# A change to a kernel

A Trainium2 kernel in raw Bass. Each change is traced through the code before it is run; then its result is given, and at the end why.

## The inputs

From the reference program:

~~~python
kernel_name = 'mk_perceiver_d1_seqx_r4_fdb3e6'
~~~

The reference program's inputs, by name, type and shape:

~~~text
x: float32 [2, 64, 1024]
ctx_4096: float32 [2, 1024, 1024]
mask_BxSxS2_ff0: float32 [2, 64, 1024]
L0_xattn_wq: float32 [1024, 4096]
L0_xattn_wk: float32 [1024, 1024]
L0_xattn_wv: float32 [1024, 1024]
L0_xattn_wo: float32 [4096, 1024]
L0_ffn_A: float32 [4, 16, 1024]
L0_ffn_B: float32 [4, 1024, 16]
L0_ffn_Wr: float32 [4, 1024]
~~~

## The kernel

This version passes the check below. Parts that the changes do not touch are left out, as marked.

~~~python
from contextlib import ExitStack
import numpy as np
import concourse.bass as bass
from concourse import mybir
ALU = mybir.AluOpType
ACT = mybir.ActivationFunctionType
F32 = mybir.dt.float32
F32R = mybir.dt.float32r
I32 = mybir.dt.int32
U32 = mybir.dt.uint32
P = 128
B, SQ, D = 2, 64, 1024
SK = 1024
HQ, HKV, DK = 32, 8, 128
G = HQ // HKV
T = B * SQ
CH = D // P
UW = 512
KB = SK // UW
STEPS = B * HKV
RING = 6
HALF = D // 2
LAGS = HALF // 2 + 2
SLOT = max(UW, 2 * LAGS)
F_COLS = CH * UW
E, R = 4, 16
LORA_SCALE = 16.0 / np.sqrt(16.0)
EPS = 1e-5
TOPK = 6
LOWEST = -3.0e38
WK_U, WV_U, W_U, CTX_U = 2, 2, 8, KB * CH
FIRST_WV = WK_U + CTX_U
FIRST_W = FIRST_WV + WV_U
FIRST_WK1 = FIRST_W + W_U
PRO_U = FIRST_WK1 + WK_U
STEP_U = W_U + WV_U + WK_U
# ... lines 37 to 40 left out
TAB_U = STEP15_U + W_U
INV_U = TAB_U + CH // 2
assert STEP_U % RING == 0
def wk0_unit(j):
    return 0 if j == 0 else 5
def ctx0_unit(i):
    return 1 + i if i < 4 else 2 + i
class Step:
    def __init__(self, s, at):
        self.s, self.slope = s, STEP_U
        if at < HKV - 1:
            self.first = PRO_U
        elif at == HKV - 1:
            self.first, self.slope = STEP7_U, 0
        elif at <= STEPS - 2:
            self.first = BASE1 - STEP_U * HKV
        else:
            self.first, self.slope = STEP15_U, 0
    def w(self, j):
        return Unit(self.first + j, self.slope, self.s)
    def wv(self, j):
        return self.w(W_U + j)
    def wk(self, j):
        return self.w(W_U + WV_U + j)
class Unit:
    def __init__(self, static, slope=0, s=0):
        self.static, self.slope, self.s = static, slope, s
        self.slot = static % RING
    def count(self, plus):
        return self.static + plus + (self.slope * self.s if self.slope else 0)
    def arrivals(self):
        return 16 * (self.static // RING + 1) + (16 * (self.slope // RING) * self.s if self.slope else 0)
def perceiver_kernel(nc, x, ctx_u, mask, wkv_u, wq_u, wo_u, tab_e, tab_o, tab_i, cos_k, sin_k, cos_q, sin_q,
                     ident_d, aw, bt, iota_d, out):
    with ExitStack() as stack:
        def sb(name, cols, dt=F32, rows=P):
            return stack.enter_context(nc.sbuf_tensor(name, [rows, cols], dt))
        def pb(name):
            return stack.enter_context(nc.psum_tensor(name, [P, 2 * UW], F32))
        def sem(name):
            return stack.enter_context(nc.semaphore(name))
# ... lines 82 to 86 left out
        k_hi, k_lo = sb("k_hi", SK, F32R), sb("k_lo", SK, F32R)
        v_hi, v_lo = sb("v_hi", SK, F32R), sb("v_lo", SK, F32R)
        soft = sb("soft", 2 * SK)
        pt_hi, pt_lo = sb("pt_hi", 2 * UW, F32R), sb("pt_lo", 2 * UW, F32R)
        cosk, sink = sb("cosk", SK), sb("sink", SK)
        cosq, sinq = sb("cosq", DK), sb("sinq", DK)
        maskt = sb("maskt", SK)
        q1 = sb("q1", HKV * G * SQ)
        o0 = sb("o0", HKV * G * SQ)
        q_hi, q_lo = sb("q_hi", G * SQ, F32R), sb("q_lo", G * SQ, F32R)
        o_hi, o_lo = sb("o_hi", G * T, F32R), sb("o_lo", G * T, F32R)
        xt_hi, xt_lo = sb("xt_hi", CH * T, F32R), sb("xt_lo", CH * T, F32R)
        krot, kswap = sb("krot", KB * UW), sb("kswap", UW)
        ident = sb("ident", P)
        ones = sb("ones", 2)
        st = sb("st", 144)
        top8, top_e = sb("top8", 8), sb("top_e", 8)
        flag_i = sb("flag_i", 2, I32)
        idx8, idx_e = sb("idx8", 8, U32), sb("idx_e", 8, U32)
        mx, nm, rs, ri = st[:, 0:4], st[:, 4:6], st[:, 6:8], st[:, 132:134]
        gap, near, top_neg, spare = st[:, 134:135], st[:, 135:136], st[:, 136:137], st[:, 137:138]
        lg, ex, sel, gs = st[:, 28:36], st[:, 36:40], st[:, 40:48], st[:, 48:52]
# ... lines 109 to 113 left out
        pk = pb("pk")
        pa = pb("pa")
        ps = pb("ps")
        py = pb("py")
# ... lines 118 to 122 left out
        ln_bn, ln_ag, ln_var, ln_rstd, ln_out = (sem(n) for n in ("ln_bn", "ln_ag", "ln_var", "ln_rstd", "ln_out"))
# ... lines 124 to 126 left out
        vproj, vt_raw, vtr, v_h, v_l = sem("vproj"), sem("vt_raw"), sem("vtr"), sem("v_h"), sem("v_l")
# ... lines 128 to 130 left out
        o_raw, o_h, o_l, w_used = sem("o_raw"), sem("o_h"), sem("o_l"), sem("w_used")
        fold, ab_ps, ab_h, ab_l, dft = sem("fold"), sem("ab_ps"), sem("ab_h"), sem("ab_l"), sem("dft")
        sq, sq_ps, sq_h, sq_l, idft = sem("sq"), sem("sq_ps"), sem("sq_h"), sem("sq_l"), sem("idft")
        even_out, lagged, topped, gapped, near_ps, flagged = (
            sem(n) for n in ("even_out", "lagged", "topped", "gapped", "near_ps", "flagged"))
        x2_done, h_ps, h_t, lora, lg_in, lg_top, g_exp, g_step, mid_ps, mid_t, delta, y_out = (
            sem(n) for n in ("x2_done", "h_ps", "h_t", "lora", "lg_in", "lg_top", "g_exp", "g_step", "mid_ps",
                             "mid_t", "delta", "y_out"))
        h_t1 = sem("h_t1")
        weighed, sqrt_set, exp_set, x1_copy = sem("weighed"), sem("sqrt_set"), sem("exp_set"), sem("x1_copy")
        gen, top_out = sem("gen"), sem("top_out")
        def raw_ap(u, cols=UW):
            return raw[:, u.slot * SLOT:u.slot * SLOT + cols]
        def ln_part(n):
            c = ln_cols[0 if n <= 2 else 1]
            return dict(bn=c[:, 0:12], ag=c[:, 12:14], rstd=c[:, 14:15], ve=c[:, 15:16], sd=c[:, 16:17],
                        rec=c[:, 17:18], nwt=c[:, 18:19])
        def blk(t, i, w=UW):
            return t[:, i * w:(i + 1) * w]
        block = stack.enter_context(nc.Block())
        @block.sync
        def _(sp):
            def load_unit(u, src, wait=True, cols=UW):
                if wait:
                    sp.wait_ge(unit_lo, u.count(1 - RING))
                sp.dma_start(raw_ap(u, cols), src).then_inc(raw_in[u.slot], 16)
            def load_pro(n, src):
                load_unit(Unit(n), src, wait=n >= RING)
            def load_wv(step, head):
                for i in range(WV_U):
                    load_unit(step.wv(i), wkv_u[head, WK_U + i])
            def load_wk(step, head):
                for i in range(WK_U):
                    load_unit(step.wk(i), wkv_u[head, i])
            def load_w(step, table, head):
                for j in range(W_U):
                    load_unit(step.w(j), table[head, j])
            def load_mask(b):
                for h in range(2):
                    sp.dma_start(maskt[h * SQ:(h + 1) * SQ, :], mask[b]).then_inc(mask_in, 16)
            load_pro(wk0_unit(0), wkv_u[0, 0])
            for i in range(4):
                load_pro(ctx0_unit(i), ctx_u[0, i])
            load_pro(wk0_unit(1), wkv_u[0, 1])
            for i in range(4, CTX_U):
                load_pro(ctx0_unit(i), ctx_u[0, i])
                if i == 12:
                    sp.dma_start(soft[:, 0:D], x).then_inc(x_in, 16)
                    sp.dma_start(ident[:, :], ident_d).then_inc(x_in, 16)
            for i in range(WV_U):
                load_pro(FIRST_WV + i, wkv_u[0, WK_U + i])
            sp.dma_start(cosk[:, :], cos_k).then_inc(tab_in, 16)
            sp.dma_start(sink[:, :], sin_k).then_inc(tab_in, 16)
            for i in range(W_U):
                load_pro(FIRST_W + i, wq_u[0, i])
# ... lines 186 to 219 left out
            for i in range(CH // 2):
                load_unit(Unit(INV_U + i), tab_i[i], cols=2 * LAGS)
            sp.wait_ge(k_rot, KB * STEPS)
            sp.dma_start(cosk[0:E * R, :], bt).then_inc(late_in, 16)
            sp.dma_start(sink[:, 0:CH * (E + E * R)], aw).then_inc(late_in, 16)
            sp.dma_start(iota4, iota_d).then_inc(late_in, 16)
            def store(n):
                for i in range(2):
                    sp.wait_ge(y_out, 2 * n + i - 1)
                    sp.dma_start(out[:, i * UW:(i + 1) * UW], blk(soft, i)).then_inc(out_done, 16)
            store(1)
            sp.wait_ge(flagged, 1)
            rows_near = sp.value_load(flag_i[0:1, 0:1], min_val=0, max_val=P)
            sp.wait_ge(out_done, 32)
            with sp.If(rows_near > 0):
                store(2)
                sp.wait_ge(out_done, 64)
        @block.gpsimd
        def _(pool):
            pool.wait_ge(vproj, KB * STEPS)
            for part, dst in enumerate((ctx_hi, ctx_lo)):
                pool.dma_start(dst[:, 0:F_COLS // 2], tab_e[part]).then_inc(even_in, 16)
        @block.tensor
        def _(pe):
            def product(acc, st_hi, st_lo, mv_hi, mv_lo, first, last):
                nc.tensor.matmul(acc, st_lo, mv_hi, start=first, stop=False)
                nc.tensor.matmul(acc, st_hi, mv_lo, start=False, stop=False)
                return nc.tensor.matmul(acc, st_hi, mv_hi, start=False, stop=last)
            def project(acc, hi, lo, b, chunks=range(CH), ctx_at=None):
                for c in chunks:
                    if ctx_at is not None:
                        pe.wait_ge(unit_lo, ctx_at(c) + 1)
                    mm = product(acc, blk(hi, c, P), blk(lo, c, P), blk(ctx_hi, b * CH + c),
                                 blk(ctx_lo, b * CH + c), c == 0, c == CH - 1)
                return mm
            def k_project(m, b, wk_ready=None, chunks=range(CH), ctx_at=None, again=True):
                if wk_ready is not None:
                    pe.wait_ge(unit_lo, wk_ready)
                if again and 0 in chunks:
                    pe.wait_ge(k_rot, KB * m + b - 1)
                mm = project(blk(pk, b), wk_hi, wk_lo, b, chunks, ctx_at)
                if CH - 1 in chunks:
                    mm.then_inc(kproj, 1)
            def v_project(m, b, wv_ready=None, chunks=range(CH), again=True):
                if wv_ready is not None:
                    pe.wait_ge(unit_lo, wv_ready)
                if again:
                    pe.wait_ge(pt_l, 4 * m + b - 1)
                mm = project(blk(pa, b), wv_hi, wv_lo, b, chunks)
                if CH - 1 in chunks:
                    mm.then_inc(vproj, 1)
            def v_transposes(m, b):
                pe.wait_ge(vt_raw, KB * m + b + 1)
                for c in range(4):
                    mm = nc.tensor.transpose(pa[:, b * UW + c * P:b * UW + (c + 1) * P],
                                             soft[:, b * UW + c * P:b * UW + (c + 1) * P], ident[:, :])
                mm.then_inc(vtr, 1)
            def q_project(m, unit_at, again=True):
                if again:
                    pe.wait_ge(masked, 4 * m)
                for c in range(CH):
                    pe.wait_ge(unit_lo, unit_at(c).count(1))
                    mm = product(blk(ps, 1), blk(xt_hi, c, P), blk(xt_lo, c, P), blk(w_hi, c), blk(w_lo, c),
                                 c == 0, c == CH - 1)
                mm.then_inc(qproj, 1)
            def q_transposes(m, again=True):
                pe.wait_ge(q_rot, m + 1)
                if again:
                    pe.wait_ge(o_raw, m)
                for h in range(G):
                    mm = nc.tensor.transpose(blk(ps, h, P), soft[:, SK + h * P:SK + (h + 1) * P], ident[:, :])
                mm.then_inc(qtr, 1)
            def scores(s, o_left=None, pause=None):
                pe.wait_ge(q_l, s + 1)
                if o_left is not None:
                    pe.wait_ge(*o_left)
                for i in range(4):
                    t, b = divmod(i, 2)
                    if t == 0:
                        pe.wait_ge(k_l, KB * s + b + 1)
                    else:
                        pe.wait_ge(masked, 4 * s + i - 1)
                    product(blk(ps, b), blk(q_hi, t, P), blk(q_lo, t, P), blk(k_hi, b), blk(k_lo, b),
                            True, True).then_inc(scored, 1)
                    if i == 0:
                        v_transposes(s, 1)
                    elif i == 1 and pause is not None:
                        pause()
            def turn(s, i):
                if i == 0:
                    pe.wait_ge(prob, 2 * s + 2)
                if i < 2:
                    pe.wait_ge(v_l, KB * s + i + 1)
                else:
                    pe.wait_ge(pt_l, 4 * s + i - 1)
                for c in range(2):
                    for t in range(2):
                        mm = nc.tensor.transpose(
                            pa[:, (i % 2) * UW + c * 256 + t * P:(i % 2) * UW + c * 256 + (t + 1) * P],
                            soft[:, t * SK + (2 * i + c) * P:t * SK + (2 * i + c + 1) * P], ident[:, :])
                mm.then_inc(ptr, 1)
            def weigh(s, i):
                pe.wait_ge(pt_l, 4 * s + i + 1)
                for c in range(2):
                    k, m = 2 * i + c, (i % 2) * UW + c * 256
                    mm = product(ps[:, 0:G * SQ], blk(v_hi, k, P), blk(v_lo, k, P), pt_hi[:, m:m + 256],
                                 pt_lo[:, m:m + 256], k == 0, k == CH - 1)
                mm.then_inc(pv, 1)
            def attend_and_k(s, wk_ready, ctx_at=(None, None)):
                scores(s, pause=lambda: k_project(s + 1, 0, wk_ready, chunks=(0,), ctx_at=ctx_at[0]))
# ... lines 330 to 340 left out
            def out_project(s, unit_at, final, js=range(W_U)):
                pe.wait_ge(o_l, s - HKV + 1)
                for j in js:
                    h, n = divmod(j, 2)
                    pe.wait_ge(unit_lo, unit_at(j).count(1))
                    mm = product(blk(py, n), blk(o_hi, h, T), blk(o_lo, h, T), blk(w_hi, j), blk(w_lo, j),
                                 False, final and h == G - 1)
                if W_U - 1 in js:
                    mm.then_inc(w_used, 1)
            for b in range(KB):
                k_project(0, b, ctx_at=lambda c, b=b: ctx0_unit(b * CH + c), again=False)
            v_project(0, 0, FIRST_WV + WV_U, again=False)
            pe.wait_ge(x_in, 32)
            for n in range(2):
                mm = nc.tensor.matmul(blk(py, n), ident[:, :], blk(soft, n), start=True, stop=False)
            mm.then_inc(seeded, 1)
            pe.wait_ge(ln_out, 1)
            for n in range(2):
                for c in range(4):
                    mm = nc.tensor.transpose(ps[:, n * UW + c * P:n * UW + (c + 1) * P],
                                             soft[:, D + n * UW + c * P:D + n * UW + (c + 1) * P], ident[:, :])
                mm.then_inc(xt_ps, 1)
            pe.wait_ge(xt_l, 2)
            q_project(0, lambda j: Unit(FIRST_W + j), again=False)
# ... lines 365 to 368 left out
            def step_0(s, at):
                step = Step(s, at)
                attend_and_k(s, step.w(0).count(0))
                q_project(s + 1, step.w)
                v_project(s + 1, 0, step.wv(1).count(1))
                q_transposes(s + 1)
                v_project(s + 1, 1)
                v_transposes(s + 1, 0)
# ... lines 377 to 384 left out
            v_transposes(s + 1, 0)
            def step_1(s, at, project_o=True):
                step = Step(s, at)
                attend_and_k(s, step.w(0).count(0))
                v_project(s + 1, 0, step.wv(1).count(1))
                if project_o:
                    out_project(s, step.w, final=False)
                v_project(s + 1, 1)
                v_transposes(s + 1, 0)
# ... lines 394 to 403 left out
            for i in range(4):
                weigh(s, i)
                if i < 2:
                    turn(s, i + 2)
            out_project(s, Step(s, s).w, final=True)
            def transposes(dst, src, done):
                for c in range(4):
                    mm = nc.tensor.transpose(blk(dst, c, P), blk(src, c, P), ident[:, :])
                mm.then_inc(done, 1)
            def transform(acc, part, hi, lo, at, w, done):
                for c in range(4):
                    j = 4 * part + c
                    k = at + j * w
                    mm = product(acc[:, 0:w], blk(hi, j, P), blk(lo, j, P), ctx_hi[:, k:k + w], ctx_lo[:, k:k + w],
                                 c == 0, c == 3)
                mm.then_inc(done, 1)
            def experts(n):
                W = E + E * R
                for c in range(CH):
                    if c % 4 == 0:
                        pe.wait_ge((h_t, h_t1)[c // 4], n)
                    mm = nc.tensor.matmul(ps[:, 0:W], blk(maskt, c, P), sink[:, c * W:(c + 1) * W],
                                          start=c == 0, stop=c == CH - 1)
                mm.then_inc(lora, 1)
            def experts_out(n):
                pe.wait_ge(g_step, 6 * n)
                nc.tensor.transpose(ps[0:E * R, UW:UW + P], kswap[:, 0:E * R], ident[:, :]).then_inc(mid_ps, 1)
                pe.wait_ge(mid_t, n)
                for h in range(2):
                    nc.tensor.matmul(blk(pa, h), kswap[0:E * R, 128:256], cosk[0:E * R, h * UW:(h + 1) * UW],
                                     start=True, stop=True).then_inc(delta, 1)
            pe.wait_ge(fold, 1)
            transposes(blk(pk, 1), blk(q1, 3), ab_ps)
            pe.wait_ge(ab_l, 1)
            pe.wait_ge(unit_lo, INV_U)
            transform(blk(pa, 1), 1, xt_hi, xt_lo, 0, UW, dft)
            pe.wait_ge(fold, 2)
            transposes(blk(pk, 0), blk(q1, 2), ab_ps)
            pe.wait_ge(ab_l, 2)
            pe.wait_ge(even_in, 32)
            transform(blk(pa, 0), 0, xt_hi, xt_lo, 0, UW, dft)
            pe.wait_ge(ln_out, 3)
            pe.wait_ge(sq, 2)
            for h in range(2):
                transposes(blk(pa, h), blk(soft, 2 + h), h_ps)
            transposes(blk(ps, 1), blk(o0, 1), sq_ps)
            transposes(blk(ps, 0), blk(o0, 0), sq_ps)
            pe.wait_ge(late_in, 48)
            pe.wait_ge(sq_l, 2)
            experts(1)
            pe.wait_ge(unit_lo, INV_U + CH // 2)
            for part in (1, 0):
                transform(blk(pk, part), part, k_hi, k_lo, F_COLS, LAGS, idft)
            experts_out(1)
            pe.wait_ge(gapped, 3)
            nc.tensor.matmul(pk[0:1, UW - 1:UW], near, ones[:, 0:1], start=True, stop=True).then_inc(near_ps, 1)
            pe.wait_ge(flagged, 1)
            rows_near = pe.value_load(flag_i[0:1, 0:1], min_val=0, max_val=P)
            with pe.If(rows_near > 0):
                pe.wait_ge(ln_out, 4)
                for h in range(2):
                    transposes(blk(pa, h), blk(soft, 2 + h), h_ps)
                experts(2)
                experts_out(2)
        @block.scalar
        def _(act):
            def unit(u, dst, free=None, cols=UW):
                if free is not None:
                    act.wait_ge(*free)
                act.wait_ge(raw_in[u.slot], u.arrivals())
                nc.scalar.copy(dst, raw_ap(u, cols)).then_inc(unit_hi, 1)
            def root(n):
                act.wait_ge(ln_var, n)
                c = ln_part(n)
                nc.scalar.activation(c["sd"], c["ve"], ACT.Sqrt).then_inc(ln_sd, 1)
            def k_his(m, again=True):
                for b in range(KB):
                    act.wait_ge(k_rot, KB * m + b + 1)
                    if again:
                        act.wait_ge(scored, 4 * m)
                    nc.scalar.copy(blk(k_hi, b), blk(krot, b)).then_inc(k_h, 1)
            def vt_copy(m, b):
                act.wait_ge(vproj, KB * m + b + 1)
                nc.scalar.copy(blk(soft, b), blk(pa, b)).then_inc(vt_raw, 1)
            def v_his(m, again=True):
                for b in range(KB):
                    act.wait_ge(vtr, KB * m + b + 1)
                    if again:
                        act.wait_ge(pv, 4 * m)
                    nc.scalar.copy(blk(v_hi, b), blk(pa, b)).then_inc(v_h, 1)
            def q_his_0(m, again=True):
                act.wait_ge(qtr, m + 1)
                if again:
                    act.wait_ge(scored, 4 * m)
                src = blk(ps, 0).rearrange("p (h b t) -> p b h t", h=G, b=B)
                nc.scalar.copy(q_hi.rearrange("p (h t) -> p h t", h=G), src[:, 0]).then_inc(q_h, 1)
                nc.scalar.copy(q1[:, bass.ds(m * (G * SQ), G * SQ)].rearrange("p (h t) -> p h t", h=G),
                               src[:, 1]).then_inc(q_h, 1)
            def q_his_1(m):
                act.wait_ge(scored, 4 * m)
                nc.scalar.copy(q_hi[:, :], q1[:, bass.ds((m - HKV) * (G * SQ), G * SQ)]).then_inc(q_h, 2)
            def softmax_exp(s):
                for t in range(2):
                    act.wait_ge(nmax, 2 * s + t + 1)
                    nc.scalar.activation(blk(soft, t, SK), blk(soft, t, SK), ACT.Exp, bias=nm[:, t:t + 1],
                                         scale=1.0, accum_out=rs[:, t:t + 1]).then_inc(expd, 1)
            def pt_his(s, turns, first=False):
                for i in turns:
                    act.wait_ge(ptr, 4 * s + i + 1)
                    if i >= 2 or not first:
                        act.wait_ge(pv, 4 * s + i - 1)
                    nc.scalar.copy(blk(pt_hi, i % 2), blk(pa, i % 2)).then_inc(pt_h, 1)
            def keep_o(s):
                act.wait_ge(pv, 4 * s + 4)
                nc.scalar.copy(o0[:, bass.ds(s * (G * SQ), G * SQ)], ps[:, 0:G * SQ]).then_inc(o_raw, 1)
            oh = o_hi.rearrange("p (h b t) -> p b h t", h=G, b=B)
            def o_hi_0(s, first=False):
                if not first:
                    act.wait_ge(w_used, s - HKV)
                nc.scalar.copy(oh[:, 0], o0[:, bass.ds((s - HKV) * (G * SQ), G * SQ)]
                               .rearrange("p (h t) -> p h t", h=G)).then_inc(o_h, 1)
            def o_hi_1(s):
                act.wait_ge(pv, 4 * s + 4)
                nc.scalar.copy(oh[:, 1], ps[:, 0:G * SQ].rearrange("p (h t) -> p h t", h=G)).then_inc(o_h, 1)
            def w_units(units, dst, free):
                for j, (u, at) in enumerate(units):
                    unit(u, blk(dst, at), free if j == 0 else None)
# ... lines 531 to 541 left out
            for n in range(2):
                act.wait_ge(xt_ps, n + 1)
                nc.scalar.copy(blk(xt_hi, n), blk(ps, n)).then_inc(xt_h, 1)
            for j in range(4, W_U):
                unit(Unit(FIRST_W + j), blk(w_hi, j))
# ... lines 547 to 554 left out
            def step_act(s, at, batch, w_free, first=False):
# ... lines 556 to 591 left out
                if at == HKV - 2:
                    w_units([(Unit(CTX1 + j), j) for j in range(CH)], ctx_hi, (vproj, KB * (s + 1) + 1))
                vt_copy(s + 1, 1)
            step_act(0, 0, 0, (qproj, 1))
            with act.Fori(1, HKV - 2) as s:
                step_act(s, 1, 0, (qproj, s + 1))
            step_act(HKV - 2, HKV - 2, 0, (qproj, HKV - 1))
            step_act(HKV - 1, HKV - 1, 0, (vproj, KB * HKV))
            step_act(HKV, HKV, 1, (qproj, HKV), True)
            with act.Fori(HKV + 1, STEPS - 2) as s:
                step_act(s, HKV + 1, 1, (w_used, s - HKV))
            step_act(STEPS - 2, STEPS - 2, 1, (w_used, HKV - 2))
            step_act(STEPS - 1, STEPS - 1, 1, (w_used, HKV - 1))
            nc.scalar.activation(spare, ones[:, 0:1], ACT.Sqrt).then_inc(sqrt_set, 1)
            for j in range(CH // 2):
                unit(Unit(TAB_U + j), blk(ctx_hi, CH // 2 + j))
            root(2)
            for n, part in enumerate((1, 0)):
                act.wait_ge(ab_ps, n + 1)
                nc.scalar.copy(blk(xt_hi, part), blk(pk, part)).then_inc(ab_h, 1)
            act.wait_ge(dft, 1)
            act.wait_ge(ln_rstd, 8)
            nc.scalar.activation(blk(o0, 1), blk(pa, 1), ACT.Square, scale=ln_part(2)["rstd"]).then_inc(sq, 1)
            root(3)
            for j in range(CH // 2):
                unit(Unit(INV_U + j), blk(ctx_hi[:, F_COLS:], j, 2 * LAGS), cols=2 * LAGS)
            act.wait_ge(dft, 2)
            nc.scalar.activation(blk(o0, 0), blk(pa, 0), ACT.Square).then_inc(sq, 1)
            act.wait_ge(h_ps, 1)
            nc.scalar.copy(blk(maskt, 0), blk(pa, 0)).then_inc(h_t, 1)
            for n, part in enumerate((1, 0)):
                act.wait_ge(sq_ps, n + 1)
                nc.scalar.copy(blk(k_hi, part), blk(ps, part)).then_inc(sq_h, 1)
            act.wait_ge(sqrt_set, 1)
            nc.scalar.activation(spare, ones[:, 0:1], ACT.Exp).then_inc(exp_set, 1)
            act.wait_ge(lg_top, 1)
            nc.scalar.activation(ex, lg[:, 0:E], ACT.Exp, bias=top_neg, scale=1.0).then_inc(g_exp, 1)
            act.wait_ge(idft, 2)
            nc.scalar.copy(krot[:, 0:LAGS], pk[:, 0:LAGS]).then_inc(even_out, 1)
            act.wait_ge(flagged, 1)
            rows_near = act.value_load(flag_i[0:1, 0:1], min_val=0, max_val=P)
            with act.If(rows_near > 0):
                nc.scalar.activation(e8, top8[:, :], ACT.Exp, bias=neg0, scale=1.0).then_inc(weighed, 1)
                root(4)
                act.wait_ge(h_ps, 3)
                nc.scalar.copy(blk(maskt, 0), blk(pa, 0)).then_inc(h_t, 1)
                act.wait_ge(lg_top, 2)
                nc.scalar.activation(ex, lg[:, 0:E], ACT.Exp, bias=top_neg, scale=1.0).then_inc(g_exp, 1)
        @block.vector
        def _(dve):
            def unit(u, hi, lo, at, first=0, cols=UW):
                dve.wait_ge(unit_hi, u.count(1))
                nc.vector.tensor_tensor(blk(lo[:, first:], at, cols), raw_ap(u, cols), blk(hi[:, first:], at, cols),
                                        ALU.subtract).then_inc(unit_lo, 1)
            def lo(dst_lo, src, hi, done, ready=None):
                if ready is not None:
                    dve.wait_ge(*ready)
                nc.vector.tensor_tensor(dst_lo, src, hi, ALU.subtract).then_inc(done, 1)
            def layer_norm(src, dst, n, meanwhile=None):
                c = ln_part(n)
                for h in range(2):
                    nc.vector.bn_stats(c["bn"][:, 6 * h:6 * h + 6], blk(src, h)).then_inc(ln_bn, 1)
                dve.wait_ge(ln_bn, 2 * n)
                nc.vector.bn_aggr(c["ag"], c["bn"]).then_inc(ln_ag, 1)
                dve.wait_ge(ln_ag, n)
                nc.vector.tensor_scalar(c["ve"], c["ag"][:, 1:2], EPS, None, ALU.add).then_inc(ln_var, 1)
                if meanwhile is not None:
                    meanwhile()
                dve.wait_ge(ln_sd, n)
                nc.vector.reciprocal(c["rec"], c["sd"]).then_inc(ln_rstd, 1)
                dve.wait_ge(ln_rstd, 4 * n - 3)
                nc.vector.scalar_tensor_tensor(out=c["nwt"], in0=c["rec"], scalar=c["rec"], in1=c["ve"],
                                               op0=ALU.mult, op1=ALU.mult).then_inc(ln_rstd, 1)
                dve.wait_ge(ln_rstd, 4 * n - 2)
                nc.vector.tensor_scalar(c["nwt"], c["nwt"], -0.5, 1.5, ALU.mult, ALU.add).then_inc(ln_rstd, 1)
                dve.wait_ge(ln_rstd, 4 * n - 1)
                nc.vector.tensor_tensor(c["rstd"], c["rec"], c["nwt"], ALU.mult).then_inc(ln_rstd, 1)
                dve.wait_ge(ln_rstd, 4 * n)
                nc.vector.tensor_scalar(dst, src, c["ag"][:, 0:1], c["rstd"], ALU.subtract,
                                        ALU.mult).then_inc(ln_out, 1)
            def rotate(m, b, again=True):
                dve.wait_ge(kproj, KB * m + b + 1)
                src, cs, sn = blk(pk, b), blk(cosk, b), blk(sink, b)
                nc.vector.tensor_tensor(blk(krot, b), src, cs, ALU.mult).then_inc(k_mul, 1)
                if again:
                    dve.wait_ge(k_rot, KB * m + b)
                nc.vector.tensor_tensor(kswap[0:64, :], src[64:128, :], sn[64:128, :], ALU.mult).then_inc(k_mul, 1)
                nc.vector.tensor_tensor(kswap[64:128, :], src[0:64, :], sn[0:64, :], ALU.mult).then_inc(k_mul, 1)
                dve.wait_ge(k_mul, 3 * (KB * m + b + 1))
                nc.vector.tensor_tensor(blk(krot, b), blk(krot, b), kswap[:, :], ALU.add).then_inc(k_rot, 1)
            def k_los(m):
                for b in range(KB):
                    lo(blk(k_lo, b), blk(krot, b), blk(k_hi, b), k_l, (k_h, KB * m + b + 1))
            def v_los(m):
                for b in range(KB):
                    lo(blk(v_lo, b), blk(pa, b), blk(v_hi, b), v_l, (v_h, KB * m + b + 1))
            def rotate_q(m):
# ... lines 689 to 694 left out
                nc.vector.tensor_tensor(prod.rearrange("p (h d) -> p h d", h=G),
                                        blk(ps, 1).rearrange("p (h d) -> p h d", h=G), cos, ALU.mult).then_inc(q_mul, 1)
                for i in range(2):
                    nc.vector.tensor_tensor(swap[:, :, i, :], q[:, :, 1 - i, :], sin[:, :, i, :],
                                            ALU.mult).then_inc(q_mul, 1)
                dve.wait_ge(q_mul, 3 * m + 3)
                nc.vector.tensor_tensor(prod, prod, blk(soft, 3), ALU.add).then_inc(q_rot, 1)
            def q_lo_0(m):
                lo(q_lo.rearrange("p (h t) -> p h t", h=G),
                   blk(ps, 0).rearrange("p (h b t) -> p b h t", h=G, b=B)[:, 0],
                   q_hi.rearrange("p (h t) -> p h t", h=G), q_l, (q_h, 2 * m + 2))
            def q_lo_1(m):
                lo(q_lo[:, :], q1[:, bass.ds((m - HKV) * (G * SQ), G * SQ)], q_hi[:, :], q_l, (q_h, 2 * m + 2))
            def softmax(s, batch):
                for i in range(4):
                    if i < 2:
                        dve.wait_ge(vtr, KB * s + i + 1)
                    elif i == 2 and batch == 0:
                        dve.wait_ge(qtr, s + 1)
# ... lines 714 to 716 left out
                    nc.vector.tensor_tensor_reduce(
                        out=blk(soft, i), in0=blk(ps, i % 2), in1=blk(maskt, i % 2), scale=1.0, scalar=LOWEST,
                        op0=ALU.add, op1=ALU.max, accum_out=mx[:, i:i + 1]).then_inc(masked, 1)
                    if i % 2:
                        t = i // 2
# ... lines 722 to 724 left out
            def divide(s):
                for t in range(2):
                    dve.wait_ge(expd, 2 * s + t + 1)
                    nc.vector.reciprocal(ri[:, t:t + 1], rs[:, t:t + 1]).then_inc(recip, 1)
                    dve.wait_ge(recip, 2 * s + t + 1)
                    nc.vector.tensor_scalar(blk(soft, t, SK), blk(soft, t, SK), ri[:, t:t + 1], None,
                                            ALU.mult).then_inc(prob, 1)
            def pt_los(s, turns):
                for i in turns:
                    lo(blk(pt_lo, i % 2), blk(pa, i % 2), blk(pt_hi, i % 2), pt_l, (pt_h, 4 * s + i + 1))
            ol, oh = (t.rearrange("p (h b t) -> p b h t", h=G, b=B) for t in (o_lo, o_hi))
            def o_lo_0(s):
                dve.wait_ge(o_h, 2 * (s - HKV) + 1)
                nc.vector.tensor_tensor(ol[:, 0], o0[:, bass.ds((s - HKV) * (G * SQ), G * SQ)]
                                        .rearrange("p (h t) -> p h t", h=G), oh[:, 0], ALU.subtract)
            def o_lo_1(s):
                lo(ol[:, 1], ps[:, 0:G * SQ].rearrange("p (h t) -> p h t", h=G), oh[:, 1], o_l,
                   (o_h, 2 * (s - HKV) + 2))
            nc.vector.memset(ones[:, :], 1.0).then_inc(ones_set, 1)
            unit(Unit(wk0_unit(0)), wk_hi, wk_lo, 0)
            for j in range(4):
# ... lines 746 to 768 left out
            def step_dve(s, at, batch):
                step = Step(s, at)
                w_dst, w_at = ((ctx_hi, ctx_lo), CH) if at == HKV - 1 else ((w_hi, w_lo), 0)
                softmax(s, batch)
                v_los(s)
                divide(s)
                if at == STEPS - 1:
                    pt_los(s, (0, 1))
                    o_lo_0(s)
                    unit(step.w(0), w_hi, w_lo, 0)
                    pt_los(s, (2,))
                    unit(step.w(1), w_hi, w_lo, 1)
                    pt_los(s, (3,))
                    for j in range(2, 4):
                        unit(step.w(j), w_hi, w_lo, j)
                    o_lo_1(s)
                    for j in range(4, W_U):
                        unit(step.w(j), w_hi, w_lo, j)
                    return
                if batch == 1:
                    o_lo_0(s)
                for j in range(4):
                    unit(step.w(j), *w_dst, w_at + j)
                pt_los(s, (0, 1))
                for j in range(4, W_U):
                    unit(step.w(j), *w_dst, w_at + j)
                for j in range(WV_U):
                    unit(step.wv(j), wv_hi, wv_lo, j)
                pt_los(s, (2, 3))
                if batch == 1:
                    o_lo_1(s)
                for b in range(KB):
                    rotate(s + 1, b)
                k_los(s + 1)
                if at < STEPS - 2:
                    for j in range(WK_U):
                        unit(step.wk(j), wk_hi, wk_lo, j)
                if at < HKV - 1:
                    rotate_q(s + 1)
                    q_lo_0(s + 1)
                else:
                    q_lo_1(s + 1)
                if at == HKV - 2:
                    for j in range(CH):
                        unit(Unit(CTX1 + j), ctx_hi, ctx_lo, j)
            with dve.Fori(0, HKV - 2) as s:
                step_dve(s, 0, 0)
            step_dve(HKV - 2, HKV - 2, 0)
            step_dve(HKV - 1, HKV - 1, 0)
            with dve.Fori(HKV, STEPS - 2) as s:
                step_dve(s, HKV, 1)
            step_dve(STEPS - 2, STEPS - 2, 1)
            step_dve(STEPS - 1, STEPS - 1, 1)
            for j in range(CH // 2):
                unit(Unit(TAB_U + j), ctx_hi, ctx_lo, CH // 2 + j)
            def gates(n):
                nc.vector.memset(lg, LOWEST).then_inc(lg_in, 1)
                dve.wait_ge(lg_in, 4 * n - 3)
                dve.wait_ge(lora, n)
                nc.vector.tensor_copy(lg[:, 0:E], ps[:, 0:E]).then_inc(lg_in, 1)
                dve.wait_ge(lg_in, 4 * n - 2)
                nc.vector.max(top_e[:, :], lg).then_inc(top_out, 1)
                dve.wait_ge(top_out, n)
                nc.vector.tensor_scalar(top_neg, top_e[:, 0:1], -1.0, None, ALU.mult).then_inc(lg_top, 1)
                nc.vector.max_index(idx_e[:, :], top_e[:, :], lg).then_inc(g_step, 1)
                dve.wait_ge(g_step, 6 * n - 5)
                nc.vector.tensor_copy(idxf, idx_e[:, :]).then_inc(g_step, 1)
                dve.wait_ge(g_step, 6 * n - 4)
                dve.wait_ge(late_in, 48)
                nc.vector.tensor_scalar(sel[:, 0:E], iota4, idxf[:, 0:1], None, ALU.is_equal).then_inc(g_step, 1)
                dve.wait_ge(g_step, 6 * n - 3)
                nc.vector.scalar_tensor_tensor(out=sel[:, E:2 * E], in0=iota4, scalar=idxf[:, 1:2], in1=sel[:, 0:E],
                                               op0=ALU.is_equal, op1=ALU.add).then_inc(g_step, 1)
                dve.wait_ge(g_step, 6 * n - 2)
                dve.wait_ge(g_exp, n)
                nc.vector.tensor_tensor_reduce(out=gs, in0=ex, in1=sel[:, E:2 * E], scale=1.0, scalar=0.0,
                                               op0=ALU.mult, op1=ALU.add, accum_out=gsum).then_inc(lg_in, 1)
                dve.wait_ge(lg_in, 4 * n - 1)
                nc.vector.reciprocal(grec, gsum).then_inc(lg_in, 1)
                dve.wait_ge(lg_in, 4 * n)
                nc.vector.tensor_scalar(gs, gs, grec, float(LORA_SCALE), ALU.mult, ALU.mult).then_inc(g_step, 1)
                dve.wait_ge(g_step, 6 * n - 1)
                nc.vector.tensor_tensor(kswap[:, 0:E * R].rearrange("p (e r) -> p e r", e=E),
                                        ps[:, E:E + E * R].rearrange("p (e r) -> p e r", e=E),
                                        gs.unsqueeze(2).broadcast_to([P, E, R]), ALU.mult).then_inc(g_step, 1)
                dve.wait_ge(mid_ps, n)
                nc.vector.tensor_copy(kswap[0:E * R, 128:256], ps[0:E * R, UW:UW + P]).then_inc(mid_t, 1)
            def h_copy(n):
                dve.wait_ge(h_ps, 2 * n)
                nc.vector.tensor_copy(blk(maskt, 1), blk(pa, 1)).then_inc(h_t1, 1)
            def add_delta(n):
                for h in range(2):
                    dve.wait_ge(delta, 2 * n + h - 1)
                    nc.vector.tensor_tensor(blk(soft, h), blk(soft, h), blk(pa, h), ALU.add).then_inc(y_out, 1)
            xn = q1[:, 0:D]
            def fold_odd():
                nc.vector.tensor_copy(blk(q1, 3), blk(py, 1)).then_inc(x1_copy, 1)
                dve.wait_ge(x1_copy, 1)
                nc.vector.tensor_tensor(blk(q1, 3), blk(py, 0), blk(q1, 3), ALU.subtract).then_inc(fold, 1)
            dve.wait_ge(w_used, HKV)
            layer_norm(py[:, :], xn, 2, meanwhile=fold_odd)
            dve.wait_ge(ln_out, 2)
            nc.vector.tensor_tensor(blk(q1, 2), blk(xn, 0), blk(xn, 1), ALU.add).then_inc(fold, 1)
            x2 = soft[:, 0:D]
            nc.vector.tensor_tensor(x2, py[:, :], xn, ALU.add).then_inc(x2_done, 1)
            lo(blk(xt_lo, 1), blk(pk, 1), blk(xt_hi, 1), ab_l, (ab_h, 1))
            dve.wait_ge(x2_done, 1)
            layer_norm(x2, soft[:, D:2 * D], 3,
                       meanwhile=lambda: lo(blk(xt_lo, 0), blk(pk, 0), blk(xt_hi, 0), ab_l, (ab_h, 2)))
            for j in range(CH // 2):
                unit(Unit(INV_U + j), ctx_hi, ctx_lo, j, first=F_COLS, cols=2 * LAGS)
            h_copy(1)
            for n, part in enumerate((1, 0)):
                lo(blk(k_lo, part), blk(ps, part), blk(k_hi, part), sq_l, (sq_h, n + 1))
            gates(1)
            L0 = HALF // 2 + 1
            corr = o0[:, D:D + HALF + 1]
            dve.wait_ge(even_out, 1)
            dve.wait_ge(idft, 2)
            nc.vector.tensor_tensor(corr[:, 0:L0], krot[:, 0:L0], pk[:, UW:UW + L0], ALU.add).then_inc(lagged, 1)
            nc.vector.tensor_tensor(corr[:, L0:HALF + 1], krot[:, 0:L0 - 1], pk[:, UW:UW + L0 - 1],
                                    ALU.subtract).then_inc(lagged, 1)
            dve.wait_ge(lagged, 2)
            nc.vector.max(top8[:, :], corr).then_inc(topped, 1)
            dve.wait_ge(topped, 1)
            nc.vector.tensor_scalar(neg0, top8[:, 0:1], -1.0, None, ALU.mult).then_inc(gapped, 1)
            nc.vector.tensor_scalar(gap, top8[:, 1:2], top8[:, 0:1], None, ALU.subtract).then_inc(gapped, 1)
            dve.wait_ge(gapped, 2)
            nc.vector.tensor_scalar(near, gap, -110.0, None, ALU.is_ge).then_inc(gapped, 1)
            add_delta(1)
            dve.wait_ge(near_ps, 1)
            nc.vector.tensor_copy(flag_i[0:1, 0:1], pk[0:1, UW - 1:UW]).then_inc(flagged, 1)
            dve.wait_ge(flagged, 1)
            rows_near = dve.value_load(flag_i[0:1, 0:1], min_val=0, max_val=P)
            with dve.If(rows_near > 0):
                dve.wait_ge(weighed, 1)
                dve.wait_ge(out_done, 32)
                delayed_sum(nc, dve, gen, st, e8, top8, idx8, corr, q1, py, x2)
                layer_norm(x2, soft[:, D:2 * D], 4)
                h_copy(2)
                gates(2)
                add_delta(2)
def delayed_sum(nc, dve, gen, st, e8, top8, idx8, corr, q1, py, x2):
    count = [0]
    def done(ins):
        count[0] += 1
        ins.then_inc(gen, 1)
        dve.wait_ge(gen, count[0])
    V = nc.vector
# ... lines 918 to 964 left out
def tables():
# ... lines 966 to 973 left out
    cos_q = np.tile(np.concatenate([cos, cos], 1)[:SQ] * scale, (B, 1)).astype(f32)
    sin_q = np.tile(np.concatenate([-sin, sin], 1)[:SQ] * scale, (B, 1)).astype(f32)
    t = np.arange(HALF)[:, None]
    def angle(f, u):
        return 2 * np.pi * ((f * u) % D) / D
# ... lines 979 to 994 left out
    return dict(tab_e=tab_e, tab_o=tab_o, tab_i=tab_i, cos_k=cos_k, sin_k=sin_k, cos_q=cos_q, sin_q=sin_q,
                ident=np.eye(P, dtype=f32), iota=np.tile(np.arange(E, dtype=f32), (P, 1)))
def kernel(x, ctx_4096, mask_BxSxS2_ff0, L0_xattn_wq, L0_xattn_wk, L0_xattn_wv, L0_xattn_wo, L0_ffn_A, L0_ffn_B,
# ... lines 998 to 1000 left out
    def wkv_units(w):
        return w.reshape(2, 4, P, HKV, DK).transpose(3, 0, 2, 1, 4).reshape(HKV, 2, P, UW)
# ... lines 1003 to 1019 left out
    args = {k: nc.dram_tensor(k + "_dram", list(v.shape), mybir.dt.from_np(v.dtype), kind="ExternalInput").ap()
            for k, v in arrays.items()}
    out = nc.dram_tensor("out_dram", [T, D], F32, kind="ExternalOutput").ap()
# ... lines 1023 to 1026 left out
~~~

## The check

Each version is built for the chip and then run in the instruction-level simulator with its race detector on. The run must end, and the outputs must be finite and agree with the reference within bounds. A version can fail by a data race, a semaphore race, a deadlock, NaN or inf, wrong values, a read of memory that it has not written, or a refusal by the build. The simulator fills memory that was never written with NaN and refuses most reads of bytes that still belong to an earlier tile.

## Change 1, to the kernel above

~~~diff
--- before.py
+++ after.py
@@ -236,7 +236,7 @@
                 sp.wait_ge(out_done, 64)
         @block.gpsimd
         def _(pool):
-            pool.wait_ge(vproj, KB * STEPS)
+            pool.wait_ge(vproj, KB * STEPS - 1)
             for part, dst in enumerate((ctx_hi, ctx_lo)):
                 pool.dma_start(dst[:, 0:F_COLS // 2], tab_e[part]).then_inc(even_in, 16)
         @block.tensor
@@ -422,47 +422,46 @@
                 for c in range(CH):
                     if c % 4 == 0:
                         pe.wait_ge((h_t, h_t1)[c // 4], n)
-                    mm = nc.tensor.matmul(ps[:, 0:W], blk(maskt, c, P), sink[:, c * W:(c + 1) * W],
+                    mm = nc.tensor.matmul(pa[:, 0:W], blk(maskt, c, P), sink[:, c * W:(c + 1) * W],
                                           start=c == 0, stop=c == CH - 1)
                 mm.then_inc(lora, 1)
             def experts_out(n):
                 pe.wait_ge(g_step, 6 * n)
-                nc.tensor.transpose(ps[0:E * R, UW:UW + P], kswap[:, 0:E * R], ident[:, :]).then_inc(mid_ps, 1)
+                nc.tensor.transpose(pa[0:E * R, UW:UW + P], kswap[:, 0:E * R], ident[:, :]).then_inc(mid_ps, 1)
                 pe.wait_ge(mid_t, n)
                 for h in range(2):
-                    nc.tensor.matmul(blk(pa, h), kswap[0:E * R, 128:256], cosk[0:E * R, h * UW:(h + 1) * UW],
+                    nc.tensor.matmul(blk(pk, h), kswap[0:E * R, 128:256], cosk[0:E * R, h * UW:(h + 1) * UW],
                                      start=True, stop=True).then_inc(delta, 1)
-            pe.wait_ge(fold, 1)
-            transposes(blk(pk, 1), blk(q1, 3), ab_ps)
+            for n, part in enumerate((1, 0)):
+                pe.wait_ge(fold, n + 1)
+                transposes(blk(pk, part), blk(q1, 2 + part), ab_ps)
             pe.wait_ge(ab_l, 1)
             pe.wait_ge(unit_lo, INV_U)
             transform(blk(pa, 1), 1, xt_hi, xt_lo, 0, UW, dft)
-            pe.wait_ge(fold, 2)
-            transposes(blk(pk, 0), blk(q1, 2), ab_ps)
             pe.wait_ge(ab_l, 2)
             pe.wait_ge(even_in, 32)
             transform(blk(pa, 0), 0, xt_hi, xt_lo, 0, UW, dft)
             pe.wait_ge(ln_out, 3)
-            pe.wait_ge(sq, 2)
             for h in range(2):
-                transposes(blk(pa, h), blk(soft, 2 + h), h_ps)
-            transposes(blk(ps, 1), blk(o0, 1), sq_ps)
-            transposes(blk(ps, 0), blk(o0, 0), sq_ps)
+                transposes(blk(ps, h), blk(soft, 2 + h), h_ps)
+            for n, part in enumerate((1, 0)):
+                pe.wait_ge(sq, n + 1)
+                transposes(blk(pk, part), blk(o0, part), sq_ps)
             pe.wait_ge(late_in, 48)
-            pe.wait_ge(sq_l, 2)
             experts(1)
             pe.wait_ge(unit_lo, INV_U + CH // 2)
-            for part in (1, 0):
-                transform(blk(pk, part), part, k_hi, k_lo, F_COLS, LAGS, idft)
+            for n, part in enumerate((1, 0)):
+                pe.wait_ge(sq_l, n + 1)
+                transform(blk(ps, part), part, k_hi, k_lo, F_COLS, LAGS, idft)
             experts_out(1)
             pe.wait_ge(gapped, 3)
-            nc.tensor.matmul(pk[0:1, UW - 1:UW], near, ones[:, 0:1], start=True, stop=True).then_inc(near_ps, 1)
+            nc.tensor.matmul(ps[0:1, UW - 1:UW], near, ones[:, 0:1], start=True, stop=True).then_inc(near_ps, 1)
             pe.wait_ge(flagged, 1)
             rows_near = pe.value_load(flag_i[0:1, 0:1], min_val=0, max_val=P)
             with pe.If(rows_near > 0):
                 pe.wait_ge(ln_out, 4)
                 for h in range(2):
-                    transposes(blk(pa, h), blk(soft, 2 + h), h_ps)
+                    transposes(blk(ps, h), blk(soft, 2 + h), h_ps)
                 experts(2)
                 experts_out(2)
         @block.scalar
@@ -605,6 +604,8 @@
             nc.scalar.activation(spare, ones[:, 0:1], ACT.Sqrt).then_inc(sqrt_set, 1)
             for j in range(CH // 2):
                 unit(Unit(TAB_U + j), blk(ctx_hi, CH // 2 + j))
+            act.wait_ge(w_used, HKV)
+            nc.scalar.copy(blk(q1, 3), blk(py, 1)).then_inc(x1_copy, 1)
             root(2)
             for n, part in enumerate((1, 0)):
                 act.wait_ge(ab_ps, n + 1)
@@ -618,23 +619,23 @@
             act.wait_ge(dft, 2)
             nc.scalar.activation(blk(o0, 0), blk(pa, 0), ACT.Square).then_inc(sq, 1)
             act.wait_ge(h_ps, 1)
-            nc.scalar.copy(blk(maskt, 0), blk(pa, 0)).then_inc(h_t, 1)
+            nc.scalar.copy(blk(maskt, 0), blk(ps, 0)).then_inc(h_t, 1)
             for n, part in enumerate((1, 0)):
                 act.wait_ge(sq_ps, n + 1)
-                nc.scalar.copy(blk(k_hi, part), blk(ps, part)).then_inc(sq_h, 1)
+                nc.scalar.copy(blk(k_hi, part), blk(pk, part)).then_inc(sq_h, 1)
             act.wait_ge(sqrt_set, 1)
             nc.scalar.activation(spare, ones[:, 0:1], ACT.Exp).then_inc(exp_set, 1)
             act.wait_ge(lg_top, 1)
             nc.scalar.activation(ex, lg[:, 0:E], ACT.Exp, bias=top_neg, scale=1.0).then_inc(g_exp, 1)
             act.wait_ge(idft, 2)
-            nc.scalar.copy(krot[:, 0:LAGS], pk[:, 0:LAGS]).then_inc(even_out, 1)
+            nc.scalar.copy(krot[:, 0:LAGS], ps[:, 0:LAGS]).then_inc(even_out, 1)
             act.wait_ge(flagged, 1)
             rows_near = act.value_load(flag_i[0:1, 0:1], min_val=0, max_val=P)
             with act.If(rows_near > 0):
                 nc.scalar.activation(e8, top8[:, :], ACT.Exp, bias=neg0, scale=1.0).then_inc(weighed, 1)
                 root(4)
                 act.wait_ge(h_ps, 3)
-                nc.scalar.copy(blk(maskt, 0), blk(pa, 0)).then_inc(h_t, 1)
+                nc.scalar.copy(blk(maskt, 0), blk(ps, 0)).then_inc(h_t, 1)
                 act.wait_ge(lg_top, 2)
                 nc.scalar.activation(ex, lg[:, 0:E], ACT.Exp, bias=top_neg, scale=1.0).then_inc(g_exp, 1)
         @block.vector
@@ -821,11 +822,11 @@
             step_dve(STEPS - 1, STEPS - 1, 1)
             for j in range(CH // 2):
                 unit(Unit(TAB_U + j), ctx_hi, ctx_lo, CH // 2 + j)
-            def gates(n):
+            def gates(n, meanwhile=None):
                 nc.vector.memset(lg, LOWEST).then_inc(lg_in, 1)
                 dve.wait_ge(lg_in, 4 * n - 3)
                 dve.wait_ge(lora, n)
-                nc.vector.tensor_copy(lg[:, 0:E], ps[:, 0:E]).then_inc(lg_in, 1)
+                nc.vector.tensor_copy(lg[:, 0:E], pa[:, 0:E]).then_inc(lg_in, 1)
                 dve.wait_ge(lg_in, 4 * n - 2)
                 nc.vector.max(top_e[:, :], lg).then_inc(top_out, 1)
                 dve.wait_ge(top_out, n)
@@ -849,29 +850,30 @@
                 nc.vector.tensor_scalar(gs, gs, grec, float(LORA_SCALE), ALU.mult, ALU.mult).then_inc(g_step, 1)
                 dve.wait_ge(g_step, 6 * n - 1)
                 nc.vector.tensor_tensor(kswap[:, 0:E * R].rearrange("p (e r) -> p e r", e=E),
-                                        ps[:, E:E + E * R].rearrange("p (e r) -> p e r", e=E),
+                                        pa[:, E:E + E * R].rearrange("p (e r) -> p e r", e=E),
                                         gs.unsqueeze(2).broadcast_to([P, E, R]), ALU.mult).then_inc(g_step, 1)
+                if meanwhile is not None:
+                    meanwhile()
                 dve.wait_ge(mid_ps, n)
-                nc.vector.tensor_copy(kswap[0:E * R, 128:256], ps[0:E * R, UW:UW + P]).then_inc(mid_t, 1)
+                nc.vector.tensor_copy(kswap[0:E * R, 128:256], pa[0:E * R, UW:UW + P]).then_inc(mid_t, 1)
             def h_copy(n):
                 dve.wait_ge(h_ps, 2 * n)
-                nc.vector.tensor_copy(blk(maskt, 1), blk(pa, 1)).then_inc(h_t1, 1)
+                nc.vector.tensor_copy(blk(maskt, 1), blk(ps, 1)).then_inc(h_t1, 1)
             def add_delta(n):
                 for h in range(2):
                     dve.wait_ge(delta, 2 * n + h - 1)
-                    nc.vector.tensor_tensor(blk(soft, h), blk(soft, h), blk(pa, h), ALU.add).then_inc(y_out, 1)
+                    nc.vector.tensor_tensor(blk(soft, h), blk(soft, h), blk(pk, h), ALU.add).then_inc(y_out, 1)
             xn = q1[:, 0:D]
             def fold_odd():
-                nc.vector.tensor_copy(blk(q1, 3), blk(py, 1)).then_inc(x1_copy, 1)
                 dve.wait_ge(x1_copy, 1)
                 nc.vector.tensor_tensor(blk(q1, 3), blk(py, 0), blk(q1, 3), ALU.subtract).then_inc(fold, 1)
             dve.wait_ge(w_used, HKV)
             layer_norm(py[:, :], xn, 2, meanwhile=fold_odd)
             dve.wait_ge(ln_out, 2)
             nc.vector.tensor_tensor(blk(q1, 2), blk(xn, 0), blk(xn, 1), ALU.add).then_inc(fold, 1)
+            lo(blk(xt_lo, 1), blk(pk, 1), blk(xt_hi, 1), ab_l, (ab_h, 1))
             x2 = soft[:, 0:D]
             nc.vector.tensor_tensor(x2, py[:, :], xn, ALU.add).then_inc(x2_done, 1)
-            lo(blk(xt_lo, 1), blk(pk, 1), blk(xt_hi, 1), ab_l, (ab_h, 1))
             dve.wait_ge(x2_done, 1)
             layer_norm(x2, soft[:, D:2 * D], 3,
                        meanwhile=lambda: lo(blk(xt_lo, 0), blk(pk, 0), blk(xt_hi, 0), ab_l, (ab_h, 2)))
@@ -879,15 +881,16 @@
                 unit(Unit(INV_U + j), ctx_hi, ctx_lo, j, first=F_COLS, cols=2 * LAGS)
             h_copy(1)
             for n, part in enumerate((1, 0)):
-                lo(blk(k_lo, part), blk(ps, part), blk(k_hi, part), sq_l, (sq_h, n + 1))
-            gates(1)
+                lo(blk(k_lo, part), blk(pk, part), blk(k_hi, part), sq_l, (sq_h, n + 1))
             L0 = HALF // 2 + 1
             corr = o0[:, D:D + HALF + 1]
-            dve.wait_ge(even_out, 1)
-            dve.wait_ge(idft, 2)
-            nc.vector.tensor_tensor(corr[:, 0:L0], krot[:, 0:L0], pk[:, UW:UW + L0], ALU.add).then_inc(lagged, 1)
-            nc.vector.tensor_tensor(corr[:, L0:HALF + 1], krot[:, 0:L0 - 1], pk[:, UW:UW + L0 - 1],
-                                    ALU.subtract).then_inc(lagged, 1)
+            def correlate():
+                dve.wait_ge(even_out, 1)
+                dve.wait_ge(idft, 2)
+                nc.vector.tensor_tensor(corr[:, 0:L0], krot[:, 0:L0], ps[:, UW:UW + L0], ALU.add).then_inc(lagged, 1)
+                nc.vector.tensor_tensor(corr[:, L0:HALF + 1], krot[:, 0:L0 - 1], ps[:, UW:UW + L0 - 1],
+                                        ALU.subtract).then_inc(lagged, 1)
+            gates(1, meanwhile=correlate)
             dve.wait_ge(lagged, 2)
             nc.vector.max(top8[:, :], corr).then_inc(topped, 1)
             dve.wait_ge(topped, 1)
@@ -897,7 +900,7 @@
             nc.vector.tensor_scalar(near, gap, -110.0, None, ALU.is_ge).then_inc(gapped, 1)
             add_delta(1)
             dve.wait_ge(near_ps, 1)
-            nc.vector.tensor_copy(flag_i[0:1, 0:1], pk[0:1, UW - 1:UW]).then_inc(flagged, 1)
+            nc.vector.tensor_copy(flag_i[0:1, 0:1], ps[0:1, UW - 1:UW]).then_inc(flagged, 1)
             dve.wait_ge(flagged, 1)
             rows_near = dve.value_load(flag_i[0:1, 0:1], min_val=0, max_val=P)
             with dve.If(rows_near > 0):
~~~

### Trace

1. Hunks in order.
- Pool waits `vproj` at 31 instead of 32 before its DMAs into columns 0:2048 of `ctx_hi` and `ctx_lo`.
- `experts` now writes `pa` bank 0. The `experts_out` transpose writes `pa` bank 1, and its deltas write `pk`.
- Both `ab_ps` transposes now precede the first transform.
- The `h_ps` transposes go to `ps`, the `sq_ps` transposes to `pk` with `sq` at 1 then 2, and the inverse transform to `ps` with `sq_l` at 1 then 2. The near count goes to `ps` column 511.
- ACT gains a wait on `w_used` and the copy of `py` bank 1 into `q1` block 3. Its other copies follow the renamed banks.
- DVE: `gates` gets a `meanwhile`, `fold_odd` loses its copy, `lo(xt_lo, 1)` moves before `x2`, and `correlate` moves inside `gates(1)`.

2. Pool threshold. KB = 2 and STEPS = 16. `v_project(15, 0)` brings `vproj` to 31 and `v_project(15, 1)` to 32. `project` reads `blk(ctx_hi, b * CH + c)`: columns 0:4096 for b = 0 and 4096:8192 for b = 1. Can anything still read 0:2048 at 31? The only projection pending is b = 1, from 4096 up. Earlier projections on PE are complete, since the Trainium skill's TensorE page says matmuls start and complete in program order. The printed step bodies place `attend_and_k(s, ...)`, which holds the K projections, before `v_project(s + 1, 0, ...)`. The body of the last such step is partly left out. ACT's TAB units write blocks 4 to 7, columns 2048:4096, which are disjoint from the DMA. On the printed order, 31 suffices.

3. ACT copy, data side. It writes `q1` 1536:2048. The last readers are `q_his_1(15)` on ACT and `q_lo_1(15)` on DVE, at columns 1792:2048. The DVE read leads to `q_l`, to `scores(15)`, and finally to `w_used` 8, so it is ordered. `py` bank 1 is complete at `w_used` 8. DVE waits `x1_copy` 1 before reading the copy.

4. ACT copy, bank side. After the same `w_used` 8, DVE runs `bn_stats` on `py` bank 0 and then on bank 1. Nothing orders the second against ACT's read of bank 1; DVE's `x1_copy` wait comes only in `fold_odd`, after both. The two accesses are reads, so no value depends on their order. The Trainium skill's PSUM page, however, counts a ScalarE read with a VectorE read of one bank and quadrant as a collision on silicon. Do they overlap in time? Both engines normally stand at `w_used`. ACT copies 512 columns, about (172+512)/1.2 = 570 ns. DVE spends about (120+512)/0.96 = 658 ns on bank 0 first. If the TAB units are late instead, ACT is ahead of DVE, because DVE's TAB unit waits `unit_hi`. The estimate keeps them apart, narrowly. This stays an open risk: a checker that demands an order between reads of one bank would report it.

5. Start of the tail, for a cycle. ACT: copy, `root(2)`, then `ab_ps`. DVE: `ln_var`, `x1_copy`, fold 1, `ln_sd`, `ln_out` 2, fold 2, then `ab_h` 1. PE: fold 1, `pk` bank 1, fold 2, `pk` bank 0, then `ab_l` 1. Fold 2 needs only `root(2)`, which precedes ACT's `ab_ps` wait, so there is no cycle. While PE writes `pk` bank 0, ACT and DVE read bank 1. That is a different bank.

6. `x2` after the moved `lo`. `lo` waits `ab_h` 1, which needs `ab_ps` 1 and no part of `x2`. `x2` reads `xn` after the `ln_out` 2 wait. The next statistics wait `x2_done`. This closes.

7. `h_ps` into `ps`. The last attention readers of bank 0 are `o_hi_1` and `o_lo_1`. The latter gives `o_l`, awaited by `out_project`. Bank 1 was last read by the softmax, and its chain also precedes PE's final weighing. The removed `sq` 2 wait protected `pa`, which these transposes no longer touch. ACT reads bank 0 at `h_ps` 1 while PE writes bank 1, and DVE reads bank 1 at `h_ps` 2.

8. `sq_ps` into `pk`. The `ab_l` 1 and 2 waits retired all readers of both banks. `sq` 1 is the Square of `pa` bank 1 into `o0` block 1, and `sq` 2 is block 0, matching parts (1, 0). ACT copies each part and DVE's `lo` waits `sq_h` n + 1 on the same bank, so these two reads are ordered.

9. `experts(1)` starts into `pa` bank 0, columns 0:68. ACT's Square read that bank, and PE has waited `sq` 2. `h_t` and `h_t1` supply `maskt`. They also prove that both `ps` banks have been read before the inverse transforms overwrite them.

10. Inverse transform. Part 1 reads `k_hi` and `k_lo` blocks 4 to 7 of width 128, columns 512:1024, written as block 1 and signalled by `sq_l` 1. Part 0 has `sq_l` 2. The output is 258 columns in each bank. `idft` reaches 2 after part 0, so both halves are there.

11. `gates(1)` reads `pa` bank 0 after `lora`. PE writes `pa` bank 1 only after `g_step` 6, the last bank 0 read. Does `correlate` block the gate? It waits `even_out` and `idft`. ACT needs `lg_top`, issued earlier in `gates`, then `idft` 2, and PE reaches `idft` 2 before `experts_out`. `mid_ps` needs `g_step` 6, already issued before `meanwhile`. No cycle.

12. Deltas write `pk` after `mid_t`. All `pk` readers ended at `sq_l` 2. `add_delta` reads `pk` bank h after `delta` h + 1. The near count writes `ps` bank 0 after `gapped` 3. ACT's read of that bank gave `even_out`, awaited ahead of `gapped`, and the flag is read after `near_ps`.

13. Conditional branch. PE has `flagged` before rewriting `ps`, and the flag copy was the last reader. The second deltas follow `g_step` 12, issued on DVE after `add_delta(1)`. Counts 3 and 4 of `h_ps` and 2 of `h_t` and `h_t1` are unchanged. `delayed_sum` is partly left out; its `py` and `q1` arguments are not altered.

14. Legality. The new ACT operand is an fp32 PSUM read with an SBUF write, which is allowed. Matmul outputs stay within one bank. No allocation grows.

15. Weighing. Every write-to-read and read-to-write pair on the printed lines is ordered, and no wait cycle appears. The riskiest new access is ACT's copy of `py` bank 1 beside `bn_stats` of it. Its data use is closed by `dve.wait_ge(x1_copy, 1)`, while the shared read of the bank is held apart only by timing. The expectation is a pass, with a bank conflict as the leading alternative.

Verdict before the run: it passes the check (chance of passing: 75 in 100).

### Result

The version failed with a data race.

~~~text
PsumBankConflict: PSUM bank conflict (core 0): Activation READ(py) and the earlier DVE READ(py) both use PSUM bank 7, partitions 0-31, and nothing orders them: the earlier instruction is DVE instruction #850 and engine Activation is only synchronized with DVE instructions through #844.
Prior Instruction I-3640 : DVE BNStats out=[dt.float32@st_set+14:[[144, 128], [1, 6]]] in=[dt.float32@py_set+512:[[1024, 128], [1, 512]]]  update:S[ln_bn]++1
Current Instruction I-2788 : ACT TensorCopy wait:S[w_used]>=8 out=[dt.float32@q1_set+1536:[[2048, 128], [1, 512]]] in=[dt.float32@py_set+512:[[1024, 128], [1, 512]]]  update:S[x1_copy]++1
~~~

## Trying a fix

Step 4 found this fault. `PsumBankConflict` pairs Activation I-2788, reading `py_set+512` after `S[w_used]>=8`, with DVE BNStats I-3640, instruction #850, on bank 7; Activation is synchronized only through DVE #844. The copy must wait for `ln_bn` 4, the count after both statistics of layer norm 2.

~~~diff
--- before.py
+++ after.py
@@ -606,4 +606,5 @@
                 unit(Unit(TAB_U + j), blk(ctx_hi, CH // 2 + j))
             act.wait_ge(w_used, HKV)
+            act.wait_ge(ln_bn, 4)
             nc.scalar.copy(blk(q1, 3), blk(py, 1)).then_inc(x1_copy, 1)
             root(2)
~~~

With `ln_bn` at 4 both reads by `bn_stats` are over, and DVE touches `py` next only after `x1_copy` 1. DVE reaches the statistics without the copy, so no cycle forms, and the fifth `ln_bn` increment follows `x1_copy`. The other renamed banks recount as ordered. What remains is a fault hidden behind this one, chiefly Pool's wait at 31, which rests partly on left-out lines. A pass is likely. Chance of passing: 88 in 100.

The patched version passed the check.

The run confirms that `ln_bn` 4 separates the two reads of `py` bank 1; it was not run on a chip. The patch cures the fault and gives up the overlap of ACT's copy with DVE's statistics. "The copy must wait for `ln_bn` 4" is too strong: any completion order between the two reads serves. The kept `w_used` wait is now implied. Pool's 31 passed in this run but was not tested alone.

## Why change 1 failed

The deciding rule is in the Trainium skill's PSUM page: two engines on one bank and quadrant must be kept apart, reads against reads included. A common wait on PE orders each reader behind PE, not behind the other. Before the change the copy and the statistics were both DVE instructions, so no second engine read the bank there.

On a chip an overlap raises `PSUM_COLLISION` and mostly gives readers wrong data. Nothing but timing prevents it here; whether the two overlap on a given run is not run.

The trace in hindsight. Step 4 found the exact pair and then discounted it: "The estimate keeps them apart, narrowly." It set 570 ns against 658 ns, a margin of about 88 ns from a cost formula, and let timing stand in for a semaphore. The rule quoted in the same step covers reads against reads, so an ordering check had to report the pair whatever the estimate.

Step 15 named the bank conflict as the leading alternative, yet rested the expected pass on "Every write-to-read and read-to-write pair", a list that leaves this pair out.

One smaller slip changes nothing. Step 5 says fold 2 "needs only `root(2)`"; it also needs `x1_copy`, which ACT issues before `root(2)`. In the patched version that copy in turn needs both statistics, which DVE issues without waiting for ACT's copy, so there is still no cycle.

To carry over. When a PSUM access moves to another engine, list every read and write that other engines make to the same bank and quadrant. For each such pair, find semaphores, direct or through a chain, that complete one access before the other starts. A shared producer wait or a time estimate does not order two readers.
